# A change to a kernel

A Trainium2 kernel in Tile for eight cores. Each change is traced through the code before it is run; then its result is given, and at the end why.

## The inputs

From the reference program:

~~~python
kernel_name = 'mk_sandwich_d1_jaxref_r4_6e304d'
~~~

The reference program's inputs, by name, type and shape, before any split over the cores:

~~~text
L0_attn_x: bfloat16 [8, 1024, 256]
L0_attn_norm_w: bfloat16 [256]
L0_attn_in_proj_w: bfloat16 [256, 1024]
L0_attn_conv_w: bfloat16 [512, 1, 4]
L0_attn_conv_b: bfloat16 [512]
L0_attn_A_log: bfloat16 [512, 16]
L0_attn_D: bfloat16 [512]
L0_attn_x_proj_w: bfloat16 [512, 33]
L0_attn_dt_proj_w: bfloat16 [1, 512]
L0_attn_dt_proj_b: bfloat16 [512]
L0_attn_out_proj_w: bfloat16 [512, 256]
L0_ffn_gate_weight: bfloat16 [16, 256]
L0_ffn_e_bias: bfloat16 [16]
L0_ffn_gate_proj: bfloat16 [16, 128, 256]
L0_ffn_up_proj: bfloat16 [16, 128, 256]
L0_ffn_down_proj: bfloat16 [16, 256, 128]
~~~

## The kernel

This version passes the check below.

~~~python
import concourse.bass as bass
import concourse.tile as tile
from concourse import mybir
from contextlib import ExitStack
bf = mybir.dt.bfloat16
f16 = mybir.dt.float16
f32 = mybir.dt.float32
u32 = mybir.dt.uint32
ALU = mybir.AluOpType
AF = mybir.ActivationFunctionType
ET = mybir.EngineType
NS = 16
CH = (256, 256, 256, 256)
NCH = len(CH)
OFF = [sum(CH[:i]) for i in range(NCH)]
LOOK, LAG = 11, 5
NB = LOOK + 2
def wait(k):
    for _ in range(k):
        yield
def input_shard_spec():
    return {"L0_attn_x": (("core_a", "core_b", "hbm"), None, None)}
def kernel(tc, ins, outs):
    nc = tc.nc
    V, A, G, P = nc.vector, nc.scalar, nc.gpsimd, nc.tensor
    out = outs[0]
    x_in = ins["L0_attn_x"]
    with ExitStack() as es:
        cst = es.enter_context(tc.sbuf_pool(name="cst", bufs=1))
        ck = es.enter_context(tc.sbuf_pool(name="ck", bufs=2))
        c1 = es.enter_context(tc.sbuf_pool(name="c1", bufs=1))
        rot = es.enter_context(tc.sbuf_pool(name="rot", bufs=3))
        sm = es.enter_context(tc.sbuf_pool(name="sm", bufs=2))
        s1 = es.enter_context(tc.sbuf_pool(name="s1", bufs=1))
        dr = es.enter_context(tc.tile_pool(name="dr", bufs=2, space=bass.MemoryType.DRAM))
        p_ub = es.enter_context(tc.psum_pool(name="p_ub", bufs=3))
        p_y = es.enter_context(tc.psum_pool(name="p_y", bufs=1))
        p_pre = es.enter_context(tc.psum_pool(name="p_pre", bufs=1))
        p_mm = es.enter_context(tc.psum_pool(name="p_mm", bufs=2))
        p_acc = es.enter_context(tc.psum_pool(name="p_acc", bufs=1))
        es.enter_context(tc.manual_schedule(engines={ET.Activation, ET.PE, ET.DVE, ET.Pool}))
        x_sb = cst.tile([128, 8, 256], bf, name="x_sb")
        xv = x_in[0].rearrange("(b p) d -> p b d", p=128)
        w_raw = rot.tile([128, 2, 1024], bf, name="w_raw", tag="s_act", bufs=2)
        wv = ins["L0_attn_in_proj_w"].rearrange("(k p) n -> p k n", p=128)
        nw = cst.tile([128, 2], bf, name="nw")
        cw = cst.tile([128, 4, 4], bf, name="cw")
        cbr = cst.tile([1, 512], bf, name="cbr")
        xp_r = cst.tile([128, 4, 33], bf, name="xp_r")
        dtwb = cst.tile([2, 512], bf, name="dtwb")
        al_r = cst.tile([128, 4, NS], bf, name="al_r")
        D_r = cst.tile([128, 4], bf, name="D_r")
        wo = cst.tile([128, 4, 256], bf, name="wo")
        eb = cst.tile([128, 16], bf, name="eb")
        nc.sync.dma_start(out=x_sb[:, 0:2], in_=xv[:, 0:2])
        nc.sync.dma_start(out=w_raw[:, :, 0:512], in_=wv[:, :, 0:512])
        with nc.allow_non_contiguous_dma(reason="small weights"):
            nc.gpsimd.dma_start(out=nw[:], in_=ins["L0_attn_norm_w"].rearrange("(k p) -> p k", p=128))
            nc.sync.dma_start(out=cw[:], in_=ins["L0_attn_conv_w"].rearrange("(b p) o k -> p b (o k)", p=128))
            nc.sync.dma_start(out=al_r[:], in_=ins["L0_attn_A_log"].rearrange("(b p) s -> p b s", p=128))
            nc.sync.dma_start(out=cbr[:], in_=ins["L0_attn_conv_b"].rearrange("(o n) -> o n", o=1))
            nc.sync.dma_start(out=xp_r[:], in_=ins["L0_attn_x_proj_w"].rearrange("(b p) n -> p b n", p=128))
            nc.sync.dma_start(out=dtwb[0:1, :], in_=ins["L0_attn_dt_proj_w"][:, :])
            nc.sync.dma_start(out=dtwb[1:2, :], in_=ins["L0_attn_dt_proj_b"].rearrange("(o n) -> o n", o=1))
            nc.sync.dma_start(out=w_raw[:, :, 512:1024], in_=wv[:, :, 512:1024])
            nc.sync.dma_start(out=D_r[:], in_=ins["L0_attn_D"].rearrange("(b p) -> p b", p=128))
        nc.sync.dma_start(out=x_sb[:, 2:8], in_=xv[:, 2:8])
        nc.sync.dma_start(out=wo[:], in_=ins["L0_attn_out_proj_w"].rearrange("(b p) n -> p b n", p=128))
        nc.sync.dma_start(out=eb[:], in_=ins["L0_ffn_e_bias"].rearrange("(o e) -> o e", o=1).to_broadcast([128, 16]))
        gwT = cst.tile([128, 2, 16], bf, name="gwT")
        gT = cst.tile([128, 2, 2048], bf, name="gT")
        uTw = cst.tile([128, 2, 2048], bf, name="uTw")
        dT = cst.tile([128, 1, 4096], bf, name="dT")
        def load_transposed():
            nc.sync.dma_start_transpose(out=gwT[:], in_=ins["L0_ffn_gate_weight"][:, :])
            nc.sync.dma_start_transpose(out=gT[:], in_=ins["L0_ffn_gate_proj"].rearrange("e i h -> (e i) h"))
            nc.sync.dma_start_transpose(out=uTw[:], in_=ins["L0_ffn_up_proj"].rearrange("e i h -> (e i) h"))
            nc.sync.dma_start_transpose(out=dT[:], in_=ins["L0_ffn_down_proj"].rearrange("e h i -> (e h) i"))
        ones = cst.tile([128, 128], f32, name="ones")
        V.memset(ones[:], 1.0)
        w16 = cst.tile([128, 256], f16, name="w16")
        V.memset(w16[:], 0.0)
        yp2 = p_y.tile([128, 2, 256], f32, name="yp2")
        ones16 = cst.tile([1, 256], f16, name="ones16")
        V.memset(ones16[:], 1.0)
        mhalf = cst.tile([128, 4, 2], f32, name="mhalf")
        V.memset(mhalf[:], -0.5)
        def ident(name, dt):
            t = cst.tile([128, 128], dt, name=name)
            G.affine_select(t[:], ones[:], pattern=[[-1, 128]], compare_op=ALU.is_equal, fill=0.0, base=0, channel_multiplier=1)
            return t
        def warm(k):
            for _ in range(k):
                P.matmul(yp2[:, 1], lhsT=w16[:, 0:128], rhs=w16[:], start=True, stop=True)
        i16 = ident("i16", f16)
        ibf = ident("ibf", bf)
        i32 = ident("i32", f32)
        iota_i = cst.tile([128, 4, 16], u32, name="iota_i")
        G.iota(iota_i[:], pattern=[[0, 4], [1, 16]], base=0, channel_multiplier=0)
        Aneg = cst.tile([128, 4, NS], f32, name="Aneg")
        A.activation(Aneg[:], al_r[:], AF.Exp)
        xl = cst.tile([128, 8, 256], f16, name="xl")
        def ln1(b0, nj):
            stt = sm.tile([128, 2, 6], f32, name="stt")
            mv = sm.tile([128, 2, 2], f32, name="mv")
            rs = sm.tile([128, 2, 2], f32, name="rs")
            xn = sm.tile([128, 2, 256], f16, name="xn")
            for j in range(nj):
                V.bn_stats(stt[:, j], x_sb[:, b0 + j])
                yield
            for j in range(nj):
                V.bn_aggr(mv[:, j], stt[:, j])
            yield
            V.tensor_scalar(rs[:, 0:nj, 0], mv[:, 0:nj, 1], 1e-5, None, op0=ALU.add)
            V.tensor_scalar(rs[:, 0:nj, 1], mv[:, 0:nj, 1], 1.0 + 1e-6, 1e-11, op0=ALU.mult, op1=ALU.add)
            yield
            G.tensor_tensor(rs[:, 0:nj], rs[:, 0:nj], mhalf[:, 0:nj], op=ALU.pow)
            yield from wait(6)
            for j in range(nj):
                V.tensor_scalar(xn[:, j], x_sb[:, b0 + j], mv[:, j, 0:1], rs[:, j, 1:2], op0=ALU.subtract, op1=ALU.mult)
            yield
            for j in range(nj):
                V.tensor_scalar(xl[:, b0 + j], x_sb[:, b0 + j], mv[:, j, 0:1], rs[:, j, 0:1], op0=ALU.subtract, op1=ALU.mult)
            return xn
        def run(g):
            try:
                while True:
                    next(g)
            except StopIteration as e:
                return e.value
        tail = [False]
        warm(18)
        xn0 = run(ln1(0, CH[0] // 128))
        w_in = cst.tile([128, 2, 1024], f16, name="w_in")
        for k in range(2):
            V.tensor_scalar(w_in[:, k, 0:512], w_raw[:, k, 0:512], nw[:, k:k + 1], None, op0=ALU.mult)
        cdiag = cst.tile([128, 4, 4, 128], f16, name="cdiag")
        for b in range(4):
            if b >= 2:
                G.affine_select(
                    cdiag[:, b], cw[:, b].unsqueeze(2).to_broadcast([128, 4, 128]),
                    pattern=[[0, 4], [-1, 128]], compare_op=ALU.is_equal, fill=0.0, base=0, channel_multiplier=1)
                continue
            for k in range(4):
                V.tensor_scalar(cdiag[:, b, k], i16[:], cw[:, b, k:k + 1], None, op0=ALU.mult)
        for k in range(2):
            V.tensor_scalar(w_in[:, k, 512:1024], w_raw[:, k, 512:1024], nw[:, k:k + 1], None, op0=ALU.mult)
        xp = cst.tile([128, 4, 64], f16, name="xp")
        G.memset(xp[:], 0.0)
        G.tensor_copy(xp[:, :, 0:1], xp_r[:, :, 0:1])
        G.tensor_copy(xp[:, :, 32:64], xp_r[:, :, 1:33])
        V.tensor_scalar(Aneg[:], Aneg[:], -1.0, None, op0=ALU.mult)
        ddiag = cst.tile([128, 4, 128], f16, name="ddiag")
        def mk_ddiag():
            G.affine_select(
                ddiag[:], D_r[:].unsqueeze(2).to_broadcast([128, 4, 128]),
                pattern=[[0, 4], [-1, 128]], compare_op=ALU.is_equal, fill=0.0, base=0, channel_multiplier=1)
        st = cst.tile([128, 4, NS], bf, name="st")
        dA = cst.tile([128, NB, 512], f16, name="dA")
        for sp in sorted({512 // t for t in CH}):
            G.memset(dA[:].rearrange("p n (s t) -> p n s t", s=sp)[:, :, :, 0], 0.0)
        hist = cst.tile([128, 4, 3], f16, name="hist")
        V.memset(hist[:], 0.0)
        ctx = [dict() for _ in range(NCH)]
        def psum(h, shape, dt_, name):
            if h % 2 == 0:
                return p_pre.tile(shape, dt_, name=name, tag="pre")
            return p_mm.tile(shape, dt_, name=name, tag="mm")
        now = [0]
        phase = [0]
        hold = [False]
        def pre(c):
            d = ctx[c]
            T = CH[c]
            nj, nb, o = T // 128, 512 // T, OFF[c] // 128
            nh = 4 // nb
            xn = xn0
            if c > 0:
                xn = yield from ln1(o, nj)
                yield from wait(3)
            xnT = c1.tile([128, 2, 256], f16, name="xnT")
            pT = p_pre.tile([128, 2, 256], f16, name="pT", tag="pre")
            for j in range(nj):
                for k in range(2):
                    P.transpose(pT[:, k, 128 * j:128 * j + 128], xn[:, j, 128 * k:128 * k + 128], i16[:])
            if c == 0:
                warm(6)
            A.copy(xnT[:, :, 0:T], pT[:, :, 0:T])
            yield from wait(2)
            xb = c1.tile([128, 4, 259], f16, name="xb")
            G.tensor_copy(xb[:, :, 0:3], hist[:])
            for h in range(nh):
                ps = psum(h, [128, nb, T], f32, "ps_in")
                for i in range(nb):
                    b = nb * h + i
                    for k in range(2):
                        P.matmul(ps[:, i], lhsT=w_in[:, k, 128 * b:128 * b + 128], rhs=xnT[:, k, 0:T], start=(k == 0), stop=(k == 1))
                A.copy(xb[:, nb * h:nb * h + nb, 3:3 + T], ps[:])
                if c == 0:
                    warm(3)
                yield
            yield
            if c + 1 < NCH:
                G.tensor_copy(hist[:], xb[:, :, T:T + 3])
            xc = ck.tile([128, 4, T], f16, name="xc")
            zs = ck.tile([128, 4, T], f16, name="zs")
            def zmm(h):
                ps = psum(h if c < 2 else 0, [128, nb, T], f32, "ps_z")
                for i in range(nb):
                    b = nb * h + i
                    for k in range(2):
                        P.matmul(ps[:, i], lhsT=w_in[:, k, 512 + 128 * b:640 + 128 * b], rhs=xnT[:, k, 0:T], start=(k == 0), stop=(k == 1))
                return ps
            def conv(h):
                ps = psum(h if c < 2 else 0, [128, nb, T], f32, "ps_cv")
                for i in range(nb):
                    b = nb * h + i
                    for k in range(4):
                        P.matmul(ps[:, i], lhsT=cdiag[:, b, k], rhs=xb[:, b, k:k + T], start=(k == 0), stop=False)
                    P.matmul(ps[:, i], lhsT=cbr[:, 128 * b:128 * b + 128], rhs=ones16[:, 0:T], start=False, stop=True)
                    yield
                return ps
            def silu(dst, h, ps):
                A.activation(dst[:, nb * h:nb * h + nb], ps[:], AF.Silu)
            g = None
            cv0 = yield from conv(0)
            if c < 2:
                if nh == 2:
                    cv1 = yield from conv(1)
                while c == 1 and now[0] < 14:
                    yield
                hold[0] = True
                silu(xc, 0, cv0)
                if nh == 2:
                    silu(xc, 1, cv1)
                yield from wait(5 if c else 0)
                zp = [zmm(0)]
                yield
                if nh == 2:
                    zp.append(zmm(1))
                yield
                for h in range(nh):
                    silu(zs, h, zp[h])
                yield from wait(2)
            else:
                while "sc" not in ctx[c - 2]:
                    yield
                g = g_phase(c - 2)
                next(g)
                yield
                hold[0] = True
                silu(xc, 0, cv0)
                next(g)
                yield from wait(2)
                cv1 = yield from conv(1)
                next(g)
                silu(xc, 1, cv1)
                yield from wait(2)
                for h in range(2):
                    ps = zmm(h)
                    next(g)
                    yield
                    silu(zs, h, ps)
                    yield
            xd_p = p_pre.tile([64, T], f32, name="xd_p", tag="pre")
            for b in range(4):
                P.matmul(xd_p[:], lhsT=xp[:, b], rhs=xc[:, b], start=(b == 0), stop=(b == 3))
            xd = ck.tile([64, T], f16, name="xd")
            if g is not None:
                next(g)
            A.activation(xd[:], xd_p[:], AF.Identity, bias=i32[0:64, 1:2])
            c_dr = dr.tile([16, T], f16, name="c_dr")
            nc.sync.dma_start(out=c_dr[:], in_=xd[48:64, :])
            Cb = ck.tile([128, NS, T], f16, name="Cb")
            for q in range(2):
                nc.sync.dma_start(out=Cb[:, 8 * q:8 * q + 8], in_=c_dr[8 * q:8 * q + 8].unsqueeze(0).to_broadcast([128, 8, T]))
            xdT_p = p_pre.tile([128, nj, 16], f32, name="xdT_p", tag="pre")
            for j in range(nj):
                for b in range(4):
                    P.matmul(xdT_p[:, j], lhsT=xc[:, b, 128 * j:128 * j + 128], rhs=xp[:, b, 32:48], start=(b == 0), stop=(b == 3))
            BT = ck.tile([128, nj, NS], f16, name="BT")
            A.copy(BT[:], xdT_p[:])
            if g is not None:
                yield from g
            else:
                yield
            dt = ck.tile([128, 4, T], f32, name="dt")
            u = c1.tile([128, 4, T], f16, name="u")
            bd = ck.tile([128, nj, NS, 128], f16, name="bd")
            def mkbd(q):
                for j in range(nj):
                    G.affine_select(
                        bd[:, j, 8 * q:8 * q + 8], BT[:, j, 8 * q:8 * q + 8].unsqueeze(2).to_broadcast([128, 8, 128]),
                        pattern=[[0, 8], [-1, 128]], compare_op=ALU.is_equal, fill=0.0, base=0, channel_multiplier=1,
                    )
                    if c > 0:
                        yield
            for h in range(nh):
                ps = psum(h, [128, nb, T], f32, "ps_dt")
                for i in range(nb):
                    b = nb * h + i
                    P.matmul(ps[:, i], lhsT=dtwb[:, 128 * b:128 * b + 128], rhs=xd[0:2, :], start=True, stop=True)
                A.activation(dt[:, nb * h:nb * h + nb], ps[:], AF.Softplus)
            if c > 0:
                d["dA0"] = ck.tile([128, 4, NS], f32, name="dA0")
                for b in range(4):
                    A.activation(d["dA0"][:, b], Aneg[:, b], AF.Exp, scale=dt[:, b, 0:1])
                d["w"] = ck.tile([128, 4, NS], f16, name="w")
            hold[0] = False
            d["dt"] = dt
            if c > 0:
                yield
            for h in range(nh):
                (V if c == 0 else G).tensor_tensor(u[:, nb * h:nb * h + nb], dt[:, nb * h:nb * h + nb], xc[:, nb * h:nb * h + nb], op=ALU.mult)
                yield
            yield from mkbd(0)
            yield from wait(2)
            uT = ck.tile([128, nj, 512], f16, name="uT")
            for j in range(nj):
                pu = psum(j, [128, 512], f16, "pu")
                for b in range(4):
                    P.transpose(pu[:, 128 * b:128 * b + 128], u[:, b, 128 * j:128 * j + 128], i16[:])
                if c == 0:
                    V.tensor_copy(uT[:, j], pu[:])
                else:
                    A.copy(uT[:, j], pu[:])
                    if j == nj - 1:
                        d["uTc"] = True
                yield
            yield from mkbd(1)
            d.update(bd=bd, Cb=Cb, xc=xc, zs=zs, uT=uT)
        ticks = []
        for c in range(NCH):
            sp = 512 // CH[c]
            for b in range(4):
                for s0 in range(0, NS, sp):
                    ticks.append((c, b, s0, sp))
        NT = len(ticks)
        ubs, hts, hcs = {}, {}, {}
        late = []
        def emit_ub(n):
            c, b, s0, sp = ticks[n]
            d = ctx[c]
            T = CH[c]
            if s0 == 0 and c > 0:
                V.tensor_tensor(d["w"][:, b], d["dA0"][:, b], st[:, b], op=ALU.mult)
            ub = p_ub.tile([128, sp, T], f32, name="ub")
            for j in range(T // 128):
                P.matmul(ub[:, :, 128 * j:128 * j + 128], lhsT=d["uT"][:, j, 128 * b:128 * b + 128], rhs=d["bd"][:, j, s0:s0 + sp], start=True, stop=(c == 0), skip_group_check=True)
                if c > 0 and j == 0:
                    P.matmul(ub[:, :, 0], lhsT=i16[:], rhs=d["w"][:, b, s0:s0 + sp], start=False, stop=True, skip_group_check=True)
            ubs[n] = ub
        def emit_exp(n):
            c, b, s0, sp = ticks[n]
            T = CH[c]
            t = dA[:, n % NB].rearrange("p (s t) -> p s t", s=sp)
            if c > 0 and T < CH[c - 1] and n - ticks.index((c, 0, 0, sp)) < NB:
                G.memset(t[:, :, 0], 0.0)
            for i in range(sp):
                A.activation(t[:, i, 1:T], ctx[c]["dt"][:, b, 1:T], AF.Exp, scale=Aneg[:, b, s0 + i:s0 + i + 1])
        def emit_scan(n):
            c, b, s0, sp = ticks[n]
            T = CH[c]
            gi = s0 // sp % 2
            if gi == 0:
                hts[0] = rot.tile([128, 2 * sp, T], bf, name="h", tag="h", bufs=4)
            h = hts[0]
            V.tensor_tensor_scan(
                h[:, gi * sp:gi * sp + sp].rearrange("p s t -> p (s t)"), dA[:, n % NB], ubs.pop(n)[:].rearrange("p s t -> p (s t)"),
                0.0, op0=ALU.mult, op1=ALU.add)
            while late:
                V.tensor_copy(*late.pop())
            if gi == 1:
                g0 = s0 - sp
                hc = rot.tile([128, 2 * sp, T], bf, name="hc", tag="hc", bufs=4)
                eng = V if n == NT - 1 else G
                eng.tensor_tensor(hc[:], h[:], ctx[c]["Cb"][:, g0:g0 + 2 * sp], op=ALU.mult)
                hcs[n] = hc
                if c + 1 < NCH:
                    late.append((st[:, b, g0:g0 + 2 * sp], h[:, :, T - 1]))
        def emit_y(n):
            if n not in hcs:
                return
            c, b, s0, sp = ticks[n]
            d = ctx[c]
            T = CH[c]
            if s0 == sp:
                P.matmul(yp2[:, b % 2, 0:T], lhsT=ddiag[:, b], rhs=d["xc"][:, b], start=True, stop=False)
            hc = hcs.pop(n)
            last = s0 + sp == NS
            for i in range(2 * sp):
                P.matmul(yp2[:, b % 2, 0:T], lhsT=ibf[:], rhs=hc[:, i], start=False, stop=(last and i == 2 * sp - 1))
            return (c, b) if last else None
        def emit_yz(cb):
            if cb is None:
                return
            c, b = cb
            d = ctx[c]
            if b == 0:
                d["yz"] = ck.tile([128, 4, CH[c]], bf, name="yz")
            V.tensor_tensor(d["yz"][:, b], yp2[:, b % 2, 0:CH[c]], d["zs"][:, b], op=ALU.mult)
            if b == 3:
                d["y_done"] = True
        def stats(dst, src):
            stt = sm.tile([128, 6], f32, name="stt2")
            V.bn_stats(stt[:], src)
            V.bn_aggr(dst, stt[:])
        def rstd(mv, nj, name="rstd"):
            r = sm.tile([128, 2], f32, name=name)
            V.tensor_scalar(r[:, 0:nj], mv[:, 0:nj, 1], 1e-5, None, op0=ALU.add)
            yield
            G.tensor_tensor(r[:, 0:nj], r[:, 0:nj], mhalf[:, 0, 0:nj], op=ALU.pow)
            yield from wait(4)
            return r
        def unit_a(c):
            d = ctx[c]
            T = CH[c]
            nj, o = T // 128, OFF[c] // 128
            while "y_done" not in d:
                yield
            if c < NCH - 1:
                yield
            yz = d["yz"]
            mv = sm.tile([128, 2, 2], f32, name="mv_o")
            x1 = sm.tile([128, nj, 256], f32, name="x1")
            xf = s1.tile([128, nj, 256], f32, name="xf")
            pp = p_mm.tile([128, nj, 256], f32, name="pp", tag="mm")
            po = pp
            if c < NCH - 1:
                po = s1.tile([128, nj, 256], f32, name="po")
            for j in range(nj):
                P.matmul(pp[:, j], lhsT=i16[:], rhs=xl[:, o + j], start=True, stop=False)
                for b in range(4):
                    P.matmul(pp[:, j], lhsT=yz[:, b, 128 * j:128 * j + 128], rhs=wo[:, b], start=False, stop=(b == 3))
            if c < NCH - 1:
                A.copy(po[:], pp[:])
                yield from wait(4)
            for j in range(nj):
                stats(mv[:, j], po[:, j])
            yield
            r = yield from rstd(mv, nj)
            mv2 = sm.tile([128, 2, 2], f32, name="mv_o2")
            for j in range(nj):
                V.scalar_tensor_tensor(x1[:, j], po[:, j], r[:, j:j + 1], x_sb[:, o + j], op0=ALU.mult, op1=ALU.add)
            if c == NCH - 1:
                P.matmul(yp2[:, 1], lhsT=i32[:], rhs=x1[:, nj - 1], start=True, stop=True)
                warm(22)
            yield
            for j in range(nj):
                stats(mv2[:, j], x1[:, j])
            yield
            r2 = yield from rstd(mv2, nj)
            m1 = sm.tile([128, 2], f32, name="m1")
            G.tensor_tensor(m1[:, 0:nj], mv[:, 0:nj, 0], r[:, 0:nj], op=ALU.mult)
            m2 = sm.tile([128, 2], f32, name="m2")
            for j in range(nj):
                V.scalar_tensor_tensor(m2[:, j:j + 1], mv2[:, j, 0:1], -1.0, r2[:, j:j + 1], op0=ALU.mult, op1=ALU.mult)
            yield
            hl = s1.tile([128, 2, nj, 256], bf, name="hl")
            xfT = sm.tile([128, 2, 2, T], bf, name="xfT")
            def transposes(pT, q, i):
                for j in range(nj):
                    for k in range(2):
                        P.transpose(pT[:, i, k, 128 * j:128 * j + 128], hl[:, q, j, 128 * k:128 * k + 128], ibf[:])
            if c == NCH - 1:
                for j in range(nj):
                    A.activation(hl[:, 0, j], x1[:, j], AF.Identity, scale=r2[:, j:j + 1], bias=m2[:, j:j + 1])
                    V.tensor_scalar(xf[:, j], x1[:, j], r2[:, j:j + 1], m2[:, j:j + 1], op0=ALU.mult, op1=ALU.add)
                for q in range(2):
                    if q == 1:
                        V.tensor_tensor(hl[:, 1], xf[:], hl[:, 0], op=ALU.subtract)
                    pT = p_mm.tile([128, 1, 2, T], bf, name="pTh", tag="mm")
                    transposes(pT, q, 0)
                    (A.copy if q == 0 else V.tensor_copy)(xfT[:, q], pT[:, 0])
            else:
                for j in range(nj):
                    A.activation(xf[:, j], x1[:, j], AF.Identity, scale=r2[:, j:j + 1], bias=m2[:, j:j + 1])
                A.copy(hl[:, 0], xf[:])
                yield from wait(2)
                G.tensor_tensor(hl[:, 1], xf[:], hl[:, 0], op=ALU.subtract)
                yield from wait(3)
                pT = p_mm.tile([128, 2, 2, T], bf, name="pTf", tag="mm")
                for q in range(2):
                    transposes(pT, q, q)
                A.copy(xfT[:], pT[:])
            d.update(x1=x1, xfT=xfT, m1=m1)
            yield from wait(2)
        def unit_b(c):
            d = ctx[c]
            T = CH[c]
            nj = T // 128
            while "xfT" not in d:
                yield
            xfT = d["xfT"]
            while hold[0]:
                yield
            pl = p_mm.tile([128, nj, 16], f32, name="pl", tag="mm")
            for j in range(nj):
                n = 0
                for q in range(2):
                    for k in range(2):
                        P.matmul(pl[:, j], lhsT=xfT[:, q, k, 128 * j:128 * j + 128], rhs=gwT[:, k], start=(n == 0), stop=(n == 3))
                        n += 1
            sc = sm.tile([128, nj, 16], f32, name="sc")
            A.activation(sc[:], pl[:], AF.Exp, scale=-1.0)
            d["sc"] = True
            yield from wait(4)
            V.tensor_scalar(sc[:], sc[:], 1.0, None, op0=ALU.add)
            yield
            V.reciprocal(sc[:], sc[:])
            yield
            sf = sm.tile([128, nj, 16], f32, name="sf")
            V.tensor_tensor(sf[:], sc[:], eb[:].unsqueeze(1).to_broadcast([128, nj, 16]), op=ALU.add)
            yield
            sv = sf[:].rearrange("p j (g a c) -> p (j g) a c", a=2, c=2)
            mx = sm.tile([128, 4 * nj, 2], f32, name="mx")
            su = sm.tile([128, 4 * nj, 2], f32, name="su")
            V.tensor_tensor(mx[:], sv[:, :, :, 0], sv[:, :, :, 1], op=ALU.max)
            V.tensor_tensor(su[:], sv[:, :, :, 0], sv[:, :, :, 1], op=ALU.add)
            gs = sm.tile([128, nj, 8], f32, name="gs")
            V.memset(gs[:], -1e30)
            yield
            gv = gs[:, :, 0:4]
            mxj = mx[:].rearrange("p (j g) a -> p j g a", j=nj)
            suj = su[:].rearrange("p (j g) a -> p j g a", j=nj)
            V.tensor_tensor(gv, mxj[:, :, :, 0], mxj[:, :, :, 1], op=ALU.add)
            yield
            V.tensor_tensor(gv, gv, suj[:, :, :, 0], op=ALU.max)
            yield
            V.tensor_tensor(gv, gv, suj[:, :, :, 1], op=ALU.max)
            yield
            g8 = sm.tile([128, nj, 8], f32, name="g8")
            gi = sm.tile([128, nj, 8], u32, name="gi")
            for j in range(nj):
                V.max(g8[:, j], gs[:, j])
            yield
            for j in range(nj):
                V.max_index(gi[:, j], g8[:, j], gs[:, j])
            yield
            gm = sm.tile([128, nj, 2, 4], f32, name="gm")
            for j in range(nj):
                V.tensor_tensor(gm[:, j], iota_i[:, 0:2, 0:4], gi[:, j, 0:2].unsqueeze(2).to_broadcast([128, 2, 4]), op=ALU.is_equal)
            yield
            gmm = sm.tile([128, nj, 4], f32, name="gmm")
            V.tensor_tensor(gmm[:], gm[:, :, 0], gm[:, :, 1], op=ALU.add)
            yield
            tm = sm.tile([128, nj, 16], f32, name="tm")
            V.tensor_tensor(
                tm[:].rearrange("p j (g a) -> p j g a", g=4), sf[:].rearrange("p j (g a) -> p j g a", g=4),
                gmm[:].unsqueeze(3).to_broadcast([128, nj, 4, 4]), op=ALU.mult)
            yield
            t8 = sm.tile([128, nj, 8], f32, name="t8")
            ti = sm.tile([128, nj, 8], u32, name="ti")
            for j in range(nj):
                V.max(t8[:, j], tm[:, j])
            yield
            for j in range(nj):
                V.max_index(ti[:, j], t8[:, j], tm[:, j])
            yield
            oh = sm.tile([128, nj, 4, 16], f32, name="oh")
            for j in range(nj):
                V.tensor_tensor(oh[:, j], iota_i[:], ti[:, j, 0:4].unsqueeze(2).to_broadcast([128, 4, 16]), op=ALU.is_equal)
            yield
            o2 = sm.tile([128, nj, 2, 16], f32, name="o2")
            V.tensor_tensor(o2[:], oh[:, :, 0:2], oh[:, :, 2:4], op=ALU.add)
            yield
            ws = sm.tile([128, nj, 16], f32, name="ws")
            V.tensor_tensor(ws[:], o2[:, :, 0], o2[:, :, 1], op=ALU.add)
            yield
            V.tensor_tensor(ws[:], ws[:], sc[:], op=ALU.mult)
            yield
            den = sm.tile([128, nj], f32, name="den")
            V.reduce_sum(den[:], ws[:], axis=mybir.AxisListType.X)
            yield
            V.tensor_scalar(den[:], den[:], 1e-20, None, op0=ALU.add)
            yield
            V.reciprocal(den[:], den[:])
            yield
            V.tensor_tensor(ws[:], ws[:], den[:].unsqueeze(2).to_broadcast([128, nj, 16]), op=ALU.mult)
            d["routed"] = True
            if c < NCH - 1:
                yield from wait(3)
            pc = p_mm.tile([16, T], f32, name="pc", tag="mm")
            for j in range(nj):
                P.transpose(pc[:, 128 * j:128 * j + 128], ws[:, j], i32[:])
            cT = sm.tile([16, T], bf, name="cT")
            if c == NCH - 1:
                yield
                V.tensor_copy(cT[:], pc[:])
            else:
                A.copy(cT[:], pc[:])
            if c == NCH - 1:
                d["cT"] = d["cB"] = cT
                return
            cd = dr.tile([16, T], bf, name="cd")
            nc.sync.dma_start(out=cd[:], in_=cT[:])
            while c > 0 and "m_done" not in ctx[c - 1]:
                yield
            cB = s1.tile([128, 16, T], bf, name="cB")
            for q in range(4):
                nc.sync.dma_start(out=cB[:, 4 * q:4 * q + 4], in_=cd[4 * q:4 * q + 4].unsqueeze(0).to_broadcast([128, 4, T]))
            if not tail[0]:
                yield from wait(16)
            d["cB"] = cB
        def half(c, w, e0):
            T = CH[c]
            ep = 512 // T
            p = p_mm.tile([128, ep, T], f32, name="pgu", tag="mm")
            for i in range(ep):
                for k in range(2):
                    P.matmul(p[:, i], lhsT=w[:, k, 128 * (e0 + i):128 * (e0 + i) + 128], rhs=ctx[c]["xfT"][:, 0, k], start=(k == 0), stop=(k == 1))
            return p
        def g_phase(c):
            d = ctx[c]
            T = CH[c]
            ep = 512 // T
            s = rot.tile([128, 16, T], bf, name="s_act", tag="s_act", bufs=2)
            pg = half(c, gT, 0)
            yield
            for e in range(0, 16, ep):
                A.activation(s[:, e:e + ep], pg[:], AF.Silu)
                if e + ep < 16:
                    pg = half(c, gT, e + ep)
                yield
            d["s"] = s
        sel = []
        def mk_sel():
            t = ck.tile([16, 16, 128], bf, name="sel", tag="Cb")
            G.affine_select(t[:], ones[0:16].unsqueeze(1).to_broadcast([16, 16, 128]), pattern=[[-1, 16], [0, 128]], compare_op=ALU.is_equal, fill=0.0, base=0, channel_multiplier=1)
            sel.append(t)
        def last_experts(c):
            d = ctx[c]
            T = CH[c]
            nj, ep = T // 128, 512 // T
            nt = 16 // ep
            s = rot.tile([128, 16, T], bf, name="s_act", tag="s_act", bufs=2)
            def up(w, i, pool, tag):
                p = pool.tile([128, ep, T], f32, name="pw" + tag, tag=tag)
                for e in range(ep):
                    for k in range(2):
                        P.matmul(p[:, e], lhsT=w[:, k, 128 * (ep * i + e):128 * (ep * i + e) + 128], rhs=d["xfT"][:, 0, k], start=(k == 0), stop=(k == 1))
                return p
            def sl(i):
                return s[:, ep * i:ep * i + ep]
            us = []
            na = nt // 2
            for i in range(nt):
                pg = up(gT, i, p_ub, "ub")
                A.activation(sl(i), pg[:], AF.Silu)
                if i >= 2 and len(us) < na:
                    pu = up(uTw, len(us), *((p_mm, "mm") if i % 2 else (p_pre, "pre")))
                    ut = rot.tile([128, ep, T], bf, name="us", tag="us", bufs=7)
                    A.copy(ut[:], pu[:])
                    G.tensor_tensor(sl(len(us)), sl(len(us)), ut[:], op=ALU.mult)
                    us.append(ut)
                yield
            ups = []
            def up_late():
                i = na + len(ups)
                ups.append(up(uTw, i, *((p_mm, "mm") if i % 2 else (p_pre, "pre"))))
            n_a = na
            def mul_a():
                nonlocal n_a
                V.tensor_tensor(sl(n_a), sl(n_a), ups[n_a - na][:], op=ALU.mult)
                n_a += 1
            up_late()
            up_late()
            while "routed" not in d:
                yield
            mul_a()
            while "cT" not in d:
                yield
            mul_a()
            pbs = []
            def bcast(i):
                pb = p_ub.tile([128, ep, T], f32, name="pb", tag="ub")
                for e in range(ep):
                    P.matmul(pb[:, e], lhsT=sel[0][:, ep * i + e], rhs=d["cT"][:], start=True, stop=True)
                if i % 2:
                    cb = rot.tile([128, ep, T], bf, name="us", tag="us", bufs=7)
                    A.copy(cb[:], pb[:])
                    pb = cb
                pbs.append(pb)
            acc = p_acc.tile([128, nj, 256], f32, name="acc", tag="acc")
            def down(i):
                for e in range(ep * i, ep * i + ep):
                    for j in range(nj):
                        P.matmul(acc[:, j], lhsT=s[:, e, 128 * j:128 * j + 128], rhs=dT[:, 0, 256 * e:256 * e + 256], start=(e == 0 and j == 0), stop=(e == 15), skip_group_check=True)
            bcast(0)
            bcast(1)
            for i in range(nt):
                if na + len(ups) < nt:
                    up_late()
                if i + 2 < nt:
                    bcast(i + 2)
                V.tensor_tensor(sl(i), sl(i), pbs[i][:], op=ALU.mult)
                if n_a < nt:
                    mul_a()
                if i >= 1:
                    down(i - 1)
            down(nt - 1)
            return acc
        def unit_m(c):
            d = ctx[c]
            T = CH[c]
            nj, ep = T // 128, 512 // T
            nt = 16 // ep
            while "sc" not in d:
                yield
            if c == NCH - 1:
                acc = yield from last_experts(c)
            elif c + 2 < NCH:
                while "s" not in d:
                    yield
            else:
                while hold[0]:
                    yield
                hold[0] = True
                yield from g_phase(c)
                hold[0] = False
            s = d.get("s")
            us = []
            n_u = n_a = n_a2 = n_dn = 0
            if c < NCH - 1:
                acc = None
            else:
                n_dn = nt
            age = []
            step = 0
            while n_dn < nt:
                if c + 2 < NCH and "uTc" not in ctx[c + 2]:
                    yield
                    continue
                if n_u < nt and n_u - n_a < 7 and (tail[0] or step % 2 == 0):
                    pu = half(c, uTw, ep * n_u)
                    ut = rot.tile([128, ep, T], bf, name="us", tag="us", bufs=7)
                    A.copy(ut[:], pu[:])
                    us.append((step, ut))
                    n_u += 1
                if us and step - us[0][0] >= (1 if tail[0] else 8) :
                    sl = s[:, ep * n_a:ep * n_a + ep]
                    V.tensor_tensor(sl, sl, us.pop(0)[1][:], op=ALU.mult)
                    n_a += 1
                elif n_a2 < n_a and "cB" in d:
                    sl = s[:, ep * n_a2:ep * n_a2 + ep]
                    cb = d["cB"][:, ep * n_a2:ep * n_a2 + ep]
                    (V if tail[0] or n_a2 % 2 == 0 else G).tensor_tensor(sl, sl, cb, op=ALU.mult)
                    n_a2 += 1
                    age.append(step)
                if age and step - age[0] >= (1 if tail[0] else 4):
                    age.pop(0)
                    if acc is None:
                        acc = p_acc.tile([128, nj, 256], f32, name="acc", tag="acc")
                    for e in range(ep * n_dn, ep * n_dn + ep):
                        for j in range(nj):
                            P.matmul(acc[:, j], lhsT=s[:, e, 128 * j:128 * j + 128], rhs=dT[:, 0, 256 * e:256 * e + 256], start=(e == 0 and j == 0), stop=(e == 15), skip_group_check=True)
                    n_dn += 1
                step += 1
                yield
            if c == NCH - 2:
                ac = s1.tile([128, nj, 256], f32, name="po")
                A.copy(ac[:], acc[:])
                finals.append(last_norm(c, ac))
                return
            d["m_done"] = True
            yield from wait(2)
            yield from last_norm(c, acc)
        finals = []
        def last_norm(c, acc):
            d = ctx[c]
            T = CH[c]
            nj = T // 128
            x1 = d["x1"]
            o = OFF[c]
            mv3 = sm.tile([128, 2, 2], f32, name="mv3")
            for j in range(nj):
                stats(mv3[:, j], acc[:, j])
                yield
            r3 = yield from rstd(mv3, nj, "rstd3")
            m3 = sm.tile([128, 2], f32, name="m3")
            V.tensor_tensor(m3[:, 0:nj], mv3[:, 0:nj, 0], r3[:, 0:nj], op=ALU.mult)
            tt = sm.tile([128, nj, 256], f32, name="tt")
            V.scalar_tensor_tensor(tt[:, 0], acc[:, 0], r3[:, 0:1], x1[:, 0], op0=ALU.mult, op1=ALU.add)
            yield
            V.tensor_tensor(m3[:, 0:nj], m3[:, 0:nj], d["m1"][:, 0:nj], op=ALU.add)
            if nj == 2:
                V.scalar_tensor_tensor(tt[:, 1], acc[:, 1], r3[:, 1:2], x1[:, 1], op0=ALU.mult, op1=ALU.add)
            yield
            fin = sm.tile([128, nj, 256], bf, name="fin")
            every = [s1.tile([128, 8, 256], bf, name="every%d" % j) for j in range(nj)]
            with tc.collective(replica_groups=[list(range(8))], shared_outs=[e[:] for e in every], sems=nj) as cc:
                for j in range(nj):
                    V.tensor_scalar(fin[:, j], tt[:, j], m3[:, j:j + 1], None, op0=ALU.subtract)
                    cc.remote_dma_broadcast_einops(every[j][:], fin[:, j], remote_sem=cc.sems[j], repeat="R p f -> S p R f")
                for j in range(nj):
                    cc.wait_inc(cc.sems[j], 16, acquire=[every[j][:]])
            ov = out[:, o:o + T, :].rearrange("r (b p) d -> p r b d", p=128)
            for j in range(nj):
                nc.sync.dma_start(out=ov[:, :, j], in_=every[j][:])
        run(pre(0))
        mk_ddiag()
        load_transposed()
        lists = [[pre(c) for c in range(1, NCH)], [unit_a(c) for c in range(NCH)], [unit_b(c) for c in range(NCH)], [unit_m(c) for c in range(NCH)]]
        cur = [0]
        npre = [1]
        def adv(i):
            if lists[i]:
                try:
                    next(lists[i][0])
                except StopIteration:
                    lists[i].pop(0)
                    if i == 0:
                        npre[0] += 1
        def need(c, key):
            while key not in ctx[c]:
                adv(0)
                for i in (1, 2, 3):
                    adv(i)
        n_exp = n_ub = 0
        def exps(n, upto):
            nonlocal n_exp
            k = 0
            c = ticks[n][0] + 1
            lazy = c < NCH and "dt" in ctx[c] and "uTc" not in ctx[c]
            while n_exp <= min(upto, NT - 1) and (k < 1 + n % 2 and (not lazy or n_exp <= n + 3) or n_exp <= n + 1):
                need(ticks[n_exp][0], "dt")
                emit_exp(n_exp)
                n_exp += 1
                k += 1
        def ubs_upto(upto):
            nonlocal n_ub
            while n_ub <= min(upto, NT - 1):
                need(ticks[n_ub][0], "uT")
                emit_ub(n_ub)
                n_ub += 1
        cb_new = None
        for n in range(NT):
            now[0] = n
            if n == NT - 24:
                mk_sel()
            c = ticks[n][0]
            if not hold[0]:
                exps(n, n + LOOK)
            else:
                exps(n, n + 1)
            ubs_upto(n + 2)
            cb, cb_new = cb_new, emit_y(n - LAG)
            for order in ((2, 0, 1, 3), (3, 2, 1, 0)):
                for i in order:
                    if i > 0 or npre[0] == c + 1:
                        adv(i)
                        if i == 2 and c == NCH - 1:
                            adv(i)
                        if i == 0 and c == 0 and (n < 14 or not hold[0] and "dt" not in ctx[1]):
                            adv(i)
                phase[0] ^= 1
                if phase[0]:
                    emit_scan(n)
            emit_yz(cb)
        emit_yz(cb_new)
        tail[0] = True
        for n in range(NT - LAG, NT):
            emit_yz(emit_y(n))
        while any(lists[1:]) or finals:
            if "routed" in ctx[NCH - 1]:
                for f in list(finals):
                    try:
                        next(f)
                    except StopIteration:
                        finals.remove(f)
            for order in ((2, 2, 1, 3), (3, 2, 2, 1)):
                for i in order:
                    adv(i)
                phase[0] ^= 1
~~~

## The check

Each version is built for the chip and then run in the instruction-level simulator with its race detector on. The run must end, and the outputs must be finite and agree with the reference within bounds. A version can fail by a data race, a semaphore race, a deadlock, NaN or inf, wrong values, a read of memory that it has not written, or a refusal by the build. The simulator fills memory that was never written with NaN and refuses most reads of bytes that still belong to an earlier tile. Tile gives a tile its slot at its first write; tiles of one tag take their slots in the order in which the code first writes them, while other ready work may be reordered; a deadlock over slots is found when the kernel is built.

## Change 1, to the kernel above

~~~diff
--- before.py
+++ after.py
@@ -443,8 +443,7 @@
             for j in range(nj):
                 V.scalar_tensor_tensor(x1[:, j], po[:, j], r[:, j:j + 1], x_sb[:, o + j], op0=ALU.mult, op1=ALU.add)
             if c == NCH - 1:
-                P.matmul(yp2[:, 1], lhsT=i32[:], rhs=x1[:, nj - 1], start=True, stop=True)
-                warm(22)
+                warm(8)
             yield
             for j in range(nj):
                 stats(mv2[:, j], x1[:, j])
@@ -504,7 +503,7 @@
             sc = sm.tile([128, nj, 16], f32, name="sc")
             A.activation(sc[:], pl[:], AF.Exp, scale=-1.0)
             d["sc"] = True
-            yield from wait(4)
+            yield from wait(4 if c != NCH - 2 else 7)
             V.tensor_scalar(sc[:], sc[:], 1.0, None, op0=ALU.add)
             yield
             V.reciprocal(sc[:], sc[:])
@@ -643,7 +642,7 @@
             def sl(i):
                 return s[:, ep * i:ep * i + ep]
             us = []
-            na = nt // 2
+            na = nt // 4
             for i in range(nt):
                 pg = up(gT, i, p_ub, "ub")
                 A.activation(sl(i), pg[:], AF.Silu)
@@ -676,7 +675,7 @@
                 pb = p_ub.tile([128, ep, T], f32, name="pb", tag="ub")
                 for e in range(ep):
                     P.matmul(pb[:, e], lhsT=sel[0][:, ep * i + e], rhs=d["cT"][:], start=True, stop=True)
-                if i % 2:
+                if True:
                     cb = rot.tile([128, ep, T], bf, name="us", tag="us", bufs=7)
                     A.copy(cb[:], pb[:])
                     pb = cb
@@ -758,6 +757,8 @@
                 step += 1
                 yield
             if c == NCH - 2:
+                while tail[0] and "xfT" not in ctx[NCH - 1]:
+                    yield
                 ac = s1.tile([128, nj, 256], f32, name="po")
                 A.copy(ac[:], acc[:])
                 finals.append(last_norm(c, ac))
@@ -778,19 +779,20 @@
                 yield
             r3 = yield from rstd(mv3, nj, "rstd3")
             m3 = sm.tile([128, 2], f32, name="m3")
-            V.tensor_tensor(m3[:, 0:nj], mv3[:, 0:nj, 0], r3[:, 0:nj], op=ALU.mult)
+            E = G if c == NCH - 2 else V
+            E.tensor_tensor(m3[:, 0:nj], mv3[:, 0:nj, 0], r3[:, 0:nj], op=ALU.mult)
             tt = sm.tile([128, nj, 256], f32, name="tt")
-            V.scalar_tensor_tensor(tt[:, 0], acc[:, 0], r3[:, 0:1], x1[:, 0], op0=ALU.mult, op1=ALU.add)
-            yield
-            V.tensor_tensor(m3[:, 0:nj], m3[:, 0:nj], d["m1"][:, 0:nj], op=ALU.add)
+            E.scalar_tensor_tensor(tt[:, 0], acc[:, 0], r3[:, 0:1], x1[:, 0], op0=ALU.mult, op1=ALU.add)
+            yield
+            E.tensor_tensor(m3[:, 0:nj], m3[:, 0:nj], d["m1"][:, 0:nj], op=ALU.add)
             if nj == 2:
-                V.scalar_tensor_tensor(tt[:, 1], acc[:, 1], r3[:, 1:2], x1[:, 1], op0=ALU.mult, op1=ALU.add)
+                E.scalar_tensor_tensor(tt[:, 1], acc[:, 1], r3[:, 1:2], x1[:, 1], op0=ALU.mult, op1=ALU.add)
             yield
             fin = sm.tile([128, nj, 256], bf, name="fin")
             every = [s1.tile([128, 8, 256], bf, name="every%d" % j) for j in range(nj)]
             with tc.collective(replica_groups=[list(range(8))], shared_outs=[e[:] for e in every], sems=nj) as cc:
                 for j in range(nj):
-                    V.tensor_scalar(fin[:, j], tt[:, j], m3[:, j:j + 1], None, op0=ALU.subtract)
+                    E.tensor_scalar(fin[:, j], tt[:, j], m3[:, j:j + 1], None, op0=ALU.subtract)
                     cc.remote_dma_broadcast_einops(every[j][:], fin[:, j], remote_sem=cc.sems[j], repeat="R p f -> S p R f")
                 for j in range(nj):
                     cc.wait_inc(cc.sems[j], 16, acquire=[every[j][:]])
@@ -836,7 +838,7 @@
         cb_new = None
         for n in range(NT):
             now[0] = n
-            if n == NT - 24:
+            if n == NT - 9:
                 mk_sel()
             c = ticks[n][0]
             if not hold[0]:
@@ -862,7 +864,7 @@
         for n in range(NT - LAG, NT):
             emit_yz(emit_y(n))
         while any(lists[1:]) or finals:
-            if "routed" in ctx[NCH - 1]:
+            if "sc" in ctx[NCH - 1]:
                 for f in list(finals):
                     try:
                         next(f)
~~~

### Trace

1. The hunks, in order.
   - unit_a, c=3: the matmul of `x1` into `yp2[:, 1]` goes, and `warm(22)` becomes `warm(8)`.
   - unit_b: c=2 waits 7 steps after `sc` instead of 4.
   - last_experts: `na` goes from `nt // 2` to `nt // 4`. This touches tags `us`, `mm`, `pre` and slices of `s`.
   - bcast: every broadcast is copied by ScalarE into a `us` tile.
   - unit_m, c=2: in the tail, the copy into `ac` waits for `xfT` of chunk 3.
   - last_norm: `E` is GpSimd for c=2 and VectorE otherwise.
   - `mk_sel` moves from tick NT-24 to NT-9 (tag `Cb`).
   - finals start at `sc` of chunk 3 instead of `routed`.

2. Warm matmuls. `warm` writes `yp2[:, 1]` with `start=True, stop=True`. Without the `x1` operand, could it overwrite the y sum of b=1 or b=3 too early? unit_a(3) passes `while "y_done" not in d`, and that key is set after `V.tensor_tensor(d["yz"][:, b], yp2[:, b % 2, ...` for b=3. The matmul is emitted after that read of the same tile, so Tile tracks write-after-read. Nothing reads `yp2` afterwards, and no accumulation group is open in its bank. `w16` is memset at the top. Closed.

3. The longer wait in unit_b(2). No first write changes its place within unit_b, since units b run one after another. Could unit_m(1) be delayed, so that `xfT(3)` takes the slot of `xfT(1)` before its last reader? unit_m(1) needs `cB(1)`, which unit_b(1) sets before unit_b(2) starts, so the new wait cannot reach it. `cB(2)` still comes after `m_done` of chunk 1.

4. `na`, with T=256, ep=2, nt=8, gives na=2. In the Silu loop, i=2 makes up(0) in `pre` and i=3 makes up(1) in `mm`; then `len(us)` is 2 and no more follow. GpSimd multiplies slices 0 and 1 from SBUF copies. The two early `up_late` calls give i=2 (`pre`) and i=3 (`mm`). Two `mul_a` calls use `ups[0]` and `ups[1]`, leaving n_a=4.
   - Trip i=0: `up_late` makes index 4, so `ups` has three entries; `mul_a` uses `ups[4-2]`, which exists.
   - Trip i=3: index 7 is made in `mm`, `mul_a` uses `ups[5]`, and n_a becomes 8.
   - Trips 4 to 7: `na + len(ups) < nt` is 8 < 8, false, and n_a < nt is also false.

   Does `down` ever read a slice lacking a factor? down(i-1) at trip i needs slice i-1's up factor. Slices 2 and 3 get it before the loop, 4 to 7 at trips 0 to 3, and down(4) first runs at trip 5. All eight slices receive both factors.

5. PSUM slots for that loop. `pre` has one buffer: index 2 is consumed by the first `mul_a` before index 4 is written, 4 at trip 0 before 6 at trip 2. `mm` has two: index 3 stays live until after `cT`, while unit_b writes `pc` to `mm`. Is a slot free for `pc`? The other was held by up(1), whose `A.copy` was emitted in the Silu loop, and `pl` was read by the Exp before `sc`. So `pc` has a slot, and no first write waits on a later instruction.

6. The `us` tag with 7 buffers. last_experts now writes 2 + 8 = 10 such tiles. Tile 8 is the copy for bcast 5, made at trip 3; it takes the slot of the first up copy, already read by GpSimd's multiply. Tile 10 is bcast 7 at trip 5; it takes the slot of bcast 0's copy, read at trip 0. Every release precedes its reuse in emission order. The PSUM `pb` buffers, 3 in `ub`, are released by the copy itself.
   The extra rounding to bf16: `cT` is bf16, `sel` holds ones and zeros, so each `pb` element is exactly one bf16 value. The copy loses nothing.

7. The tail wait in unit_m(2). Does unit_a(3) depend on anything behind it? It uses `pp` and `pTh` in `mm`, plus `x1`, `xf`, `hl` and `xfT`. unit_m(2) has no undrained `mm` tile once `n_dn` reaches 8. unit_a(3) never uses `po`, and does not use `acc`. `adv(1)` runs in every tail round, so `xfT` appears and the loop ends. The accumulator `acc` of chunk 3 is written only in unit_m(3), after `A.copy(ac[:], acc[:])` is emitted.

8. GpSimd in last_norm. The Trainium skill's PSUM page says GpSimd cannot access PSUM. Does `acc` here lie in PSUM? For c=2 the argument is `ac = s1.tile(... name="po")`, in SBUF; chunks 0, 1 and 3 pass PSUM but take VectorE. `mv3`, `r3`, `m1`, `x1`, `tt`, `fin` are SBUF. The operations are elementwise with [128,1] fp32 scalars; the skill does not list scalar_tensor_tensor for GpSimd, nor rule it out. The skill's GpSimd page warns about consecutive Pool instructions reading another core's partitions; each instruction here reads only its own partitions, and Tile adds dependencies besides.

9. `mk_sel`. NT is 4·32 = 128, so it moves from tick 104 to 119. The fifth tile of tag `Cb` takes chunk 2's slot, whose last reader is tick 95. Chunk 3's Cb occupies the other. `sel[0]` is first used by bcast after chunk 3's `cT`, well past tick 119. Its 4096 bytes fit in the 8192 of Cb.

10. Earlier finals. Starting at `sc` interleaves last_norm(2) with routing of chunk 3. Shared tags: `stt2` is written and consumed inside `stats`; `mv3`, `rstd3`, `m3`, `tt`, `fin` have two buffers and only last_norm(3) follows. `x1(2)` and `m1(2)` keep their slots because chunk 3 is last. From the collective to the output DMAs there is no yield, so the single-buffered `every0` and `every1` are handled as one piece. All cores run the same sequence, and the broadcast waits on nothing emitted later. `finals` is filled before unit_m(3) can be advanced.

11. Weighing. No fault was established in indices, slots or ordering. The riskiest new access is GpSimd's read of `acc` in last_norm, closed by `A.copy(ac[:], acc[:])` into an SBUF tile for exactly c=2. Remaining doubt lies in the builder accepting scalar_tensor_tensor on GpSimd. The forecast is a pass.

Verdict before the run: it passes the check (chance of passing: 86 in 100).

### Result

The version was refused by the build.

~~~text
ValueError: I-3405: Engine Pool is invalid for TensorScalarPtr instruction. Must be DVE. A scalar_tensor_tensor runs only on the Vector engine (DVE), and the compiler refuses the program. Use nc.vector.scalar_tensor_tensor
~~~

## Trying a fix

The message says that a `scalar_tensor_tensor` is issued on Pool and that only DVE may run it. The change sets `E = G if c == NCH - 2 else V` in `last_norm`. For c=2, `E` is GpSimd, so both `E.scalar_tensor_tensor` lines, for `tt[:, 0]` and `tt[:, 1]` (nj is 2), are illegal. Step 11 held this only as a doubt. No other printed `scalar_tensor_tensor` uses `E` or `G`; those in `unit_a` use `V`. A repair can give these two instructions to VectorE in every chunk. Changing `E` itself would also recall the two `tensor_tensor` operations and the `tensor_scalar` for `fin`, which the message does not name, and would undo the offload altogether.

~~~diff
--- before.py
+++ after.py
@@ -783,9 +783,9 @@
             E.tensor_tensor(m3[:, 0:nj], mv3[:, 0:nj, 0], r3[:, 0:nj], op=ALU.mult)
             tt = sm.tile([128, nj, 256], f32, name="tt")
-            E.scalar_tensor_tensor(tt[:, 0], acc[:, 0], r3[:, 0:1], x1[:, 0], op0=ALU.mult, op1=ALU.add)
+            V.scalar_tensor_tensor(tt[:, 0], acc[:, 0], r3[:, 0:1], x1[:, 0], op0=ALU.mult, op1=ALU.add)
             yield
             E.tensor_tensor(m3[:, 0:nj], m3[:, 0:nj], d["m1"][:, 0:nj], op=ALU.add)
             if nj == 2:
-                E.scalar_tensor_tensor(tt[:, 1], acc[:, 1], r3[:, 1:2], x1[:, 1], op0=ALU.mult, op1=ALU.add)
+                V.scalar_tensor_tensor(tt[:, 1], acc[:, 1], r3[:, 1:2], x1[:, 1], op0=ALU.mult, op1=ALU.add)
             yield
             fin = sm.tile([128, nj, 256], bf, name="fin")
~~~

Both refused instructions now run on VectorE with unchanged operands, and Tile orders them against the GpSimd work on `fin`, which reads `tt`. No tile or slot is added. The remaining risk is a second refusal: `E.tensor_scalar` on Pool takes a [128,1] operand, and the message names a TensorScalarPtr instruction, though its explanation speaks only of `scalar_tensor_tensor`. A scheduling or slot fault hidden by the build refusal is less likely. Chance of passing: 81 in 100.

The patched version passed the check.

The run confirms that the build accepts the version once the two fused calls are on VectorE, and that the simulator's check then passes; the patched version was not run on a chip. The patch cures the fault and adds no order of its own. It gives up the GpSimd share of those two [128, 256] computations for c=2. A `G.tensor_tensor` with `r3` broadcast, then one adding `x1`, might keep it; that was not tried.

## Why change 1 failed

The rule that decides the case comes from the build's message: a `scalar_tensor_tensor` runs only on the Vector engine, wherever its operands lie. Before the change, `last_norm` wrote both calls on `V` for every chunk, so the choice of chunk could not bring the operation to Pool. There is no program, so nothing reaches a chip.

The trace in hindsight. Step 8 left the decisive point open. It settled where `acc` lies, through `ac = s1.tile(... name="po")`, but not whether Pool has the operation. Step 11 named that as the remaining doubt and still forecast a pass.

The printed kernel held a hint, not a proof: every `scalar_tensor_tensor` in it is on `V`, even the tiny `m2` one, while the plain product beside it, which writes `m1`, is on `G`. The firm rule came with the message.

The refusal did not extend to the neighbouring operations. In the patched version the two `tensor_tensor` calls on `m3` and the `tensor_scalar` with a [128,1] operand that writes `fin` stay on GpSimd for c=2, and the build accepts them.

Step 6 counts 2 + 8 = 10 `us` tiles and then speaks of "Tile 8" for bcast 5 and "Tile 10" for bcast 7. Counted from 1, bcast 5 is the eighth and bcast 7 the tenth, so its slots hold.

To carry over. When a change moves a call from VectorE to GpSimd, check that the operation exists on Pool as well as where its operands lie; a `scalar_tensor_tensor` is refused there even with every operand in SBUF.
